# A change to a kernel

A Trainium2 kernel in Tile for eight cores. Each change is traced through the code before it is run; then its result is given, and at the end why.

## The inputs

From the reference program:

~~~python
kernel_name = 'mk_cond_seq_d2_seqx_r4_20015c'
~~~

The reference program's inputs, by name, type and shape, before any split over the cores:

~~~text
x: bfloat16 [8, 512, 288]
cond_1152: bfloat16 [8, 288]
L0_cond_P: bfloat16 [288, 64]
L0_cond_W: bfloat16 [2016, 288]
L0_cond_b: bfloat16 [2016]
L1_cond_w_adaln: bfloat16 [288, 1728]
L1_cond_b_adaln: bfloat16 [1728]
L1_cond_w_qkv: bfloat16 [288, 864]
L1_cond_b_qkv: bfloat16 [864]
L1_cond_w_proj: bfloat16 [288, 288]
L1_cond_b_proj: bfloat16 [288]
L1_cond_w_gate: bfloat16 [288, 4]
L1_cond_w1: bfloat16 [4, 288, 1152]
L1_cond_b1: bfloat16 [4, 1152]
L1_cond_w2: bfloat16 [4, 1152, 288]
L1_cond_b2: bfloat16 [4, 288]
~~~

## The kernel

This version passes the check below. Parts that the changes do not touch are left out, as marked.

~~~python
import numpy as np
from concourse import mybir
import concourse.bass as bass
F = mybir.dt.float32
BF = mybir.dt.bfloat16
H = mybir.dt.float16
I32 = mybir.dt.int32
A = mybir.AluOpType
AF = mybir.ActivationFunctionType
AX = mybir.AxisListType
# ... lines 11 to 21 stand in the diff
    import ml_dtypes
    u = np.triu(np.ones((64, 64)), 1)
    e = np.eye(64)
    c = np.concatenate([e, -u - 0.5 * e, -3.0 * e, u, -0.5 * u, e / 24.0], axis=1).astype(np.float32)
    i = np.arange(64)
    idx = i * (127 - i) // 2 - i
    return np.eye(128).astype(ml_dtypes.bfloat16), c, idx.astype(np.int32).reshape(64, 1)
def kernel(tc, ins, outs):
    nc = tc.nc
    V, S, T, G, SY = nc.vector, nc.scalar, nc.tensor, nc.gpsimd, nc.sync
    inp_, cnp, idxnp = _consts()
    ident_dram = nc.inline_tensor(inp_, name="kident")
    cdram = nc.inline_tensor(cnp, name="kconsts")
    idram = nc.inline_tensor(idxnp, name="kidx")
    mm = T.matmul
    x_in, cond_in = ins["x"], ins["cond_1152"]
    vdram = nc.dram_tensor("vflat", [8, 252], F, kind="Internal")
    with tc.tile_pool(name="res", bufs=1) as res, tc.tile_pool(name="wk", bufs=2) as wk:
# ... lines 40 to 42 left out
        S.dma_start(out=cond_sb[:], in_=cond_in[:, :])
# ... lines 44 to 46 left out
        S.dma_start(out=W_sb[:], in_=ins["L0_cond_W"][:, :].rearrange("(t p) c -> p t c", p=126))
# ... lines 48 to 58 left out
        pid = G.partition_id()
        G.dma_start(out=cown[:], in_=cond_in[bass.ds(pid, 1), :])
# ... lines 61 to 92 left out
        idf = cst[0:64, 0:64]
# ... lines 94 to 104 left out
        identh = res.tile([128, 128], H, name="identh")
        V.tensor_copy(identh[:], identb[:])
        wqk = res.tile([96, 3, 2, 16, 32], BF, name="wqk")
# ... lines 108 to 112 left out
        on = res.tile([128, 4, 288], H, name="on")
        x1 = res.tile([128, 4, 288], F, name="x1")
        modc = res.tile([128, 12], F, name="modc")
        b1c = res.tile([128, 36], F, name="b1c")
        zcol = res.tile([96, 1], F, name="zcol")
        V.memset(zcol[:], 0.0)
        gmsa = res.tile([128, 288], F, name="gmsa")
        gmlp = res.tile([128, 288], F, name="gmlp")
        bcol = res.tile([128, 8], F, name="bcol")
        wpg = res.tile([96, 3, 288], H, name="wpg")
        bpg = res.tile([1, 288], H, name="bpg")
        okq = res.tile([64, 4], F, name="okq")
        oka = res.tile([128, 2], F, name="oka")
        dens = res.tile([128, 4, 4, 4], F, name="dens")
        ones_f = res.tile([128, 1], F, name="ones_f")
# ... lines 128 to 134 stand in the diff
            nb = pool.tile([128, 4], F, name="nb", bufs=1)
            xh = pool.tile([128, 4, 288], H, name="xh", bufs=1)
            for b in range(2):
                for c in (2 * b, 2 * b + 1):
                    V.bn_stats(out=st[:, c, :], in_=x_rot[:, c, :])
                    V.bn_aggr(out=mv[:, c, :], in_=st[:, c, :])
                V.tensor_scalar(out=rs[:, 2 * b:2 * b + 2], in0=mv[:, 2 * b:2 * b + 2, 1], scalar1=1e-6, scalar2=None, op0=A.add)
                G.tensor_tensor(out=rs[:, 2 * b:2 * b + 2], in0=rs[:, 2 * b:2 * b + 2], in1=nhalf[:, 0:2], op=A.pow)
            for b in range(2):
                c0, c1 = 2 * b, 2 * b + 1
                V.scalar_tensor_tensor(out=nb[:, c1:c1 + 1], in0=mv[:, c1, 0:1], scalar=-1.0, in1=rs[:, c1:c1 + 1],
                                       op0=A.mult, op1=A.mult)
# ... lines 147 to 157 stand in the diff
                        S.activation(dst, tp[:, k, :], AF.Identity, scale=modc[0:96, 3 + k:4 + k], bias=modc[0:96, k:k + 1])
                    else:
                        V.tensor_scalar(out=dst, in0=tp[:, k, :], scalar1=modc[0:96, 3 + k:4 + k],
                                        scalar2=modc[0:96, k:k + 1], op0=A.mult, op1=A.add)
        with tc.tile_pool(name="p1", bufs=2) as p1, \
             tc.tile_pool(name="ps1", bufs=1, space=PSUM) as ps1:
            def stt(out, in0, sc_, in1, op1=A.add):
                V.scalar_tensor_tensor(out=out, in0=in0, scalar=sc_, in1=in1, op0=A.mult, op1=op1)
            plan = []
            seq = [0]
            def at(t, fn):
                plan.append((t, seq[0], fn))
                seq[0] += 1
            R = {}
            def silu2(rows, src_t, nm):
                th = p1.tile([rows, 288], F, name=nm + "th", bufs=1)
                S.activation(th[:], src_t[:], AF.Tanh, scale=0.5)
                o = p1.tile([rows, 288], H, name=nm + "o", bufs=1)
                V.scalar_tensor_tensor(out=o[:], in0=th[:], scalar=1.0, in1=src_t[:], op0=A.add, op1=A.mult)
# ... lines 177 to 179 left out
            def v_b():
                wt_ps = ps1.tile([96, 3, 256], BF, name="wt_ps", tag="mi")
# ... lines 182 to 186 left out
                S.copy(WT[:], wt_ps[:, :, 0:252])
                sct_ps = ps1.tile([96, 3, 8], H, name="sct_ps", tag="mi2")
                for k in range(3):
                    T.transpose(out=sct_ps[:, k, :], in_=R["sc"][:, 96 * k:96 * k + 96], identity=identh[0:8, 0:8])
# ... lines 191 to 193 left out
            def v_c():
                v_ps = ps1.tile([8, 252], F, name="v_ps", tag="mi")
                for k in range(3):
                    mm(v_ps[:], lhsT=R["scT"][:, k, :], rhs=R["WT"][:, k, :], start=(k == 0), stop=False)
                mm(v_ps[:], lhsT=twos1[0:1, :], rhs=bL0[:], start=False, stop=True)
                vs = res.tile([8, 252], F, name="vs")
                S.copy(vs[:], v_ps[:])
                R["vs"] = vs
            def v_d():
                with tc.collective(replica_groups=[list(range(8))], shared_outs=[vdram[:, :]], sems=1) as cc:
                    (rs,) = cc.sems
                    inc = cc.remote_dma_broadcast_einops(vdram[:, :], R["vs"][:], remote_sem=rs, rearrange="R S f -> S R f")
                    cc.wait_inc(rs, inc, acquire=[vdram[:, :]])
                Au = p1.tile([64, 64], F, name="Au", bufs=1)
                V.memset(Au[:, 0:1], 0.0)
                G.indirect_dma_start(out=Au[:, 1:64], out_offset=None,
                                     in_=vdram[:, :].rearrange("r (f o) -> (r f) o", o=1),
# ... lines 211 to 224 stand in the diff
                    mm(g_ps[:], lhsT=P_sb[:, c, :], rhs=P_sb[:, c, :], start=(c == 0), stop=(c == 2))
                junk = p1.tile([64, 64], F, name="junk")
                dg = p1.tile([64, 1], F, name="dg", bufs=1)
                V.tensor_tensor_reduce(out=junk[:], in0=g_ps[:], in1=idf, op0=A.mult, op1=A.add,
                                       scale=1.0, scalar=0.0, accum_out=dg[:])
                G_sb = res.tile([64, 64], F, name="G_sb")
                V.tensor_copy(G_sb[:], g_ps[:])
                dsc = p1.tile([64, 1], F, name="dsc", bufs=1)
                G.tensor_tensor(out=dsc[:], in0=dg[:], in1=nhalf[0:64, 0:1], op=A.pow)
                R["G"], R["dsc"] = G_sb, dsc
            def n_pt():
                pt_ps = ps1.tile([64, 288], BF, name="pt_ps", tag="mi2")
# ... lines 237 to 239 left out
                S.copy(PT[:], pt_ps[:])
                R["PT"] = PT
            def n_init():
                dsc = R["dsc"]
                X = p1.tile([64, 64], F, name="X", bufs=3)
                V.tensor_scalar(out=X[:], in0=idf, scalar1=dsc[:, 0:1], scalar2=None, op0=A.mult)
                gd_ps = ps1.tile([64, 64], F, name="gd_ps", tag="ch")
                mm(gd_ps[:], lhsT=R["G"][:], rhs=X[:], start=True, stop=True)
                Msb = p1.tile([64, 64], F, name="Msb", bufs=2)
                V.scalar_tensor_tensor(out=Msb[:], in0=gd_ps[:], scalar=dsc[:, 0:1], in1=idm3, op0=A.mult, op1=A.add)
# ... lines 250 to 252 left out
            def n_h1():
                t_ps = ps1.tile([64, 64], F, name="t_ps", tag="ch")
# ... lines 255 to 257 left out
                m_ps = ps1.tile([64, 64], F, name="m_ps", tag="ch2")
                mm(m_ps[:], lhsT=idf, rhs=idm3, start=True, stop=False)
                R["T"], R["mps"] = T_sb, m_ps
            def n_h2():
                Cm, m_ps = R["C"], R["mps"]
                mm(m_ps[:], lhsT=Cm[:], rhs=R["T"][:], start=False, stop=True)
                x_ps = ps1.tile([64, 64], F, name="x_ps", tag="xp")
# ... lines 265 to 268 left out
                S.copy(Mn[:], m_ps[:])
                Xn = p1.tile([64, 64], F, name="Xn", tag="X", bufs=3)
                S.copy(Xn[:], x_ps[:])
                R["X"], R["C"], R["M"] = Xn, Cn, Mn
            def n_xt(nm):
                def f():
                    xt_ps = ps1.tile([64, 64], F, name=nm + "xt", tag="xp")
                    mm(xt_ps[:], lhsT=R["X"][:], rhs=R["C"][:], start=True, stop=True)
                    XT = p1.tile([64, 64], F, name=nm + "XT", bufs=1)
                    S.copy(XT[:], xt_ps[:])
                    R[nm] = XT
                return f
            def n_w(nm, full):
                def f():
                    XT, PT = R[nm], R["PT"]
                    w_ps = ps1.tile([64, 128], F, name=nm + "w", tag="xp")
                    mm(w_ps[:, 0:64], lhsT=PT[:, 0:64], rhs=XT[:], start=True, stop=True)
                    mm(w_ps[:, 64:128], lhsT=XT[:], rhs=PT[:, 0:64], start=True, stop=True)
                    WWh = p1.tile([64, 128], H, name=nm + "WWh", bufs=1)
                    S.copy(WWh[:], w_ps[:])
                    R[nm + "h"] = WWh
                    if full:
                        WW = p1.tile([64, 128], F, name="WW", bufs=1)
                        S.copy(WW[:], w_ps[:])
                        WWl = p1.tile([64, 128], H, name="WWl", bufs=1)
                        V.tensor_tensor(out=WWl[:], in0=w_ps[:], in1=WWh[:], op=A.subtract)
                        R["WW"], R["WWl"] = WW, WWl
                return f
            at(13.5, n_gram)
            at(14.6, n_pt)
            at(15.3, n_init)
# ... lines 300 to 310 stand in the diff
                G.tensor_tensor(out=d_[:], in0=d_[:], in1=idf, op=A.subtract)
                G.tensor_tensor(out=d_[:], in0=d_[:], in1=d_[:], op=A.mult)
                R["mchk"] = d_
            def n_check2():
                mx_ = p1.tile([64, 1], F, name="mchx", bufs=1)
                V.tensor_reduce(out=mx_[:], in_=R["mchk"][:], axis=AX.X, op=A.add)
                V.tensor_scalar(out=okq[:, 0:1], in0=mx_[:], scalar1=3e-5, scalar2=None, op0=A.is_le)
# ... lines 318 to 340 stand in the diff
                    V.tensor_tensor_reduce(out=jk[:], in0=src[:, 0:64], in1=idf, op0=A.mult, op1=A.add,
                                           scale=0.5, scalar=-0.5, accum_out=v_[:])
                    state["vp"], state["v"] = state.get("v"), v_
                    if last:
                        return
                    dt = H if lowout else F
                    Un = p1.tile([64, 64], dt, name="Un", tag="Un" + str(lowout))
                    V.tensor_tensor(out=Un[:], in0=src[:, 0:64], in1=mU, op=A.mult)
                    hp = p1.tile([64, 1], F, name="hp", tag="hp")
                    V.tensor_scalar(out=hp[:], in0=v_[:], scalar1=-0.5, scalar2=v_[:, 0:1], op0=A.is_ge, op1=A.add)
                    rr = p1.tile([64, 1], F, name="rr", tag="rr")
                    V.reciprocal(rr[:], hp[:])
                    Ln = p1.tile([64, 64], dt, name="Ln", tag="Ln" + str(lowout))
# ... lines 354 to 370 stand in the diff
                Am = p1.tile([64, 64], F, name="Am", bufs=1)
                stt(Am[:], Au[:], 0.5 / (1 << SQ), mU, op1=A.mult)
                V.tensor_copy(w1_sb[0:1, 0, :, 0:1], Au[0:1, 1:5].rearrange("p (e o) -> p e o", o=1))
                V.tensor_copy(w1r[:, 0, 0:1], zcol[:])
                V.tensor_copy(w2_sb[0:1, 0:36:9, 0:1], Au[0:1, 1:5].rearrange("p (e o) -> p e o", o=1))
                for e in range(4):
                    SY.dma_start(out=w1_sb[:, :, e, :], in_=ins["L1_cond_w1"][e, 0:256].rearrange("(k p) n -> p k n", p=128))
                for r in range(3):
                    SY.dma_start(out=w1r[32 * r:32 * r + 32, :, :], in_=ins["L1_cond_w1"][:, 256:288, :].rearrange("e p n -> p e n"))
                for e in range(4):
                    SY.dma_start(out=w2_sb[:, 9 * e:9 * e + 9, :], in_=ins["L1_cond_w2"][e].rearrange("(m p) n -> p m n", p=128))
                at_ps = ps1.tile([64, 64], F, name="at_ps", tag="ex")
                T.transpose(out=at_ps[:], in_=Am[:], identity=idf)
# ... lines 384 to 388 left out
            def e_b():
                B, nB = R["B"], R["nB"]
                B2 = p1.tile([64, 64], F, name="B2", bufs=1)
                e_ps = ps1.tile([64, 128], F, name="e_ps0", tag="ex")
                mm(e_ps[:, 0:64], lhsT=nB[:], rhs=B[:], start=True, stop=True)
                S.copy(B2[:], e_ps[:, 0:64])
                R["B2"] = B2
            def e_c():
                B, B2 = R["B"], R["B2"]
                e_ps = ps1.tile([64, 128], F, name="e_ps1", tag="ex")
# ... lines 399 to 401 left out
                S.copy(B34[:], e_ps[:])
# ... lines 403 to 405 left out
                stt(e0[:], B2[:], 0.5, idf)
                R["B34"], R["q1"], R["e0"] = B34, q1, e0
            def e_d():
# ... lines 409 to 420 left out
                V.tensor_tensor(out=LL[:, 0:64], in0=e0[:], in1=o0[:], op=A.add)
                V.tensor_tensor(out=LL[:, 64:128], in0=e0[:], in1=o0[:], op=A.subtract)
                e_ps = ps1.tile([64, 128], F, name="e_ps2", tag="ex")
                mm(e_ps[:], lhsT=B4, rhs=QQ[:], start=True, stop=True)
                RR = p1.tile([64, 128], F, name="RR", tag="RR")
                V.tensor_tensor(out=RR[:], in0=e_ps[:], in1=LL[:], op=A.add)
                R["RR"] = RR
            def e_q(last):
                def f():
                    RR = R["RR"]
                    e_ps = ps1.tile([64, 128], F, name="e_ps3", tag="ex")
                    mm(e_ps[:, 0:64], lhsT=RR[:, 64:128], rhs=RR[:, 0:64], start=True, stop=True)
                    mm(e_ps[:, 64:128], lhsT=RR[:, 0:64], rhs=RR[:, 64:128], start=True, stop=True)
                    if last:
                        FT = res.tile([64, 64], F, name="FT")
                        V.tensor_tensor(out=FT[:], in0=e_ps[:, 64:128], in1=idf, op=A.subtract)
                        R["FT"] = FT
                    else:
                        RRn = p1.tile([64, 128], F, name="RRn", tag="RR")
# ... lines 440 to 454 stand in the diff
            def a_so2():
                so = R["so"]
                so_ps = ps1.tile([96, 4], F, name="so_ps", tag="mi2")
                for k in range(3):
                    mm(so_ps[:, k:k + 1], lhsT=so[0:1, 96 * k:96 * k + 96], rhs=ones1[0:1, 0:1], start=True, stop=True)
                sO = p1.tile([96, 3], H, name="sO", bufs=1)
                S.activation(sO[:], so_ps[:, 0:3], AF.Copy, scale=0.5)
                sOb = p1.tile([96, 3, 128], H, name="sOb", bufs=1)
                S.copy(sOb[:], sO[:].unsqueeze(2).to_broadcast([96, 3, 128]))
                R["sO"], R["sOb"] = sO, sOb
            def a_bt():
                bc_ps = ps1.tile([128, 8], BF, name="bc_ps", tag="mi2")
                T.transpose(out=bc_ps[:, 0:4], in_=bq_r[:].rearrange("g j d -> g (j d)"), identity=identb[0:4, 0:4])
                T.transpose(out=bc_ps[:, 4:8], in_=bk_r[:].rearrange("g j d -> g (j d)"), identity=identb[0:4, 0:4])
                S.activation(bcol[:, 0:4], bc_ps[:, 0:4], AF.Copy, scale=hd)
                S.copy(bcol[:, 4:8], bc_ps[:, 4:8])
            def a_b1():
                b1_ps = ps1.tile([128, 36], BF, name="b1_ps", tag="mi2")
                T.transpose(out=b1_ps[:], in_=b1_r[:], identity=identb[0:36, 0:36])
                S.copy(b1c[:], b1_ps[:])
            def a_bv():
                bv_ps = ps1.tile([96, 4], F, name="bv_ps", tag="mi2")
# ... lines 477 to 479 left out
                S.copy(bvT[:], bv_ps[:, 0:3])
                R["bvT"] = bvT
            def a_bv2():
                bw_ps = ps1.tile([1, 288], F, name="bw_ps", tag="mi2")
# ... lines 484 to 487 left out
                S.copy(R["bw"][:], bw_ps[:])
            def a_mc(vi, m):
                def f():
                    if "mc" not in R:
                        R["mc"] = ps1.tile([128, 12], F, name="mc_ps", tag="mc")
                    v6 = (0, 1, 3, 4)[vi]
                    ci = 3 * vi + m
                    outs_ = []
                    if vi < 2:
                        outs_ = [(0, 96, 288 * v6 + 96 * m)]
                    elif m < 2:
                        outs_ = [(0, 128, 288 * v6 + 128 * m)]
                    else:
                        outs_ = [(32 * r, 32, 288 * v6 + 256) for r in range(3)]
                    for p0, n, col in outs_:
                        for k in range(3):
                            mm(R["mc"][p0:p0 + n, ci:ci + 1], lhsT=wada[:, k, col:col + n], rhs=R["sO"][:, k:k + 1],
                               start=(k == 0), stop=False)
# ... lines 506 to 519 stand in the diff
                        R["gp"] = ps1.tile([128, 288], F, name="gp", tag="mi")
                    gp = R["gp"]
                    if k < 3:
                        mm(gp[:], lhsT=R["sOb"][:, k, :], rhs=wada[:, k, 288 * v6:288 * v6 + 288], start=(k == 0), stop=False)
                    else:
# ... lines 525 to 547 stand in the diff
                        R["xT"] = p1.tile([96, 3, 512], BF, name="xT", bufs=1)
                    xt = ps1.tile([96, 512], BF, name="xt", tag="mi")
                    for c in range(4):
                        T.transpose(out=xt[:, 128 * c:128 * c + 128], in_=x_sb[:, c, 96 * k:96 * k + 96], identity=identb[:])
                    S.copy(R["xT"][:, k, :], xt[:])
                return f
# ... lines 554 to 560 stand in the diff
                        S.copy(R["Y0"][:], R["yps"][:])
                return f
            def x_z():
                X5b = p1.tile([64, 64], H, name="X5b", bufs=1)
                S.copy(X5b[:], R["wb"][:])
                z_ps = ps1.tile([64, 512], F, name="z_ps", tag="mi2")
                mm(z_ps[:], lhsT=X5b[:], rhs=R["Y0"][:], start=True, stop=True)
                zT = p1.tile([64, 512], H, name="zT", bufs=1)
                S.copy(zT[:], z_ps[:])
                R["zT"] = zT
            def x_u():
                ut_ps = ps1.tile([64, 288], F, name="ut_ps", tag="mi2")
                mm(ut_ps[:], lhsT=R["wb"][:], rhs=R["PT"][:], start=True, stop=True)
                UT = p1.tile([64, 288], H, name="UT", bufs=1)
# ... lines 575 to 588 stand in the diff
                sg0 = p1.tile([64, 1], F, name="sg0", bufs=1)
                sg = p1.tile([64, 1], F, name="sg", bufs=1)
                V.tensor_scalar(out=sg0[:], in0=state["v"][:], scalar1=-0.5, scalar2=-2.0, op0=A.is_ge, op1=A.mult)
# ... lines 592 to 605 stand in the diff
                V.tensor_scalar(out=dv[:, 1:2], in0=state["v"][:], scalar1=0.5, scalar2=None, op0=A.add)
                V.tensor_tensor(out=dv[:], in0=dv[:], in1=dv[:], op=A.mult)
                V.tensor_scalar(out=dv[:, 0:1], in0=dv[:, 0:1], scalar1=9.0, scalar2=1e-13, op0=A.mult, op1=A.add)
                V.tensor_tensor(out=okq[:, 1:2], in0=dv[:, 1:2], in1=dv[:, 0:1], op=A.is_gt)
            def a_wp():
# ... lines 611 to 618 stand in the diff
                    fn()
        fr_pool.__exit__(None, None, None)
        def exact_rotation(pf, psf):
            big = 1e15
            Wm = pf.tile([64, 128], F, name="Wm")
            Uf = pf.tile([64, 64], F, name="Uf")
            Lf = pf.tile([64, 64], F, name="Lf")
            tm = pf.tile([64, 64], F, name="tm")
            vf = pf.tile([64, 1], F, name="vf")
            hf = pf.tile([64, 1], F, name="hf")
            rf = pf.tile([64, 1], F, name="rf")
            def clamp(out, in_):
                V.tensor_scalar(out=out, in0=in_, scalar1=big, scalar2=-big, op0=A.min, op1=A.max)
            def sweeps(shift):
                V.memset(Uf[:], 0.0)
                V.memset(Lf[:], 0.0)
                with tc.For_i(0, 66, 1):
                    s_ps = psf.tile([64, 128], F, name="sf")
                    mm(s_ps[:], lhsT=idf, rhs=Wm[:], start=True, stop=False)
                    mm(s_ps[:, 0:64], lhsT=Lf[:], rhs=Uf[:], start=False, stop=False)
                    mm(s_ps[:, 64:128], lhsT=Uf[:], rhs=Lf[:], start=False, stop=True)
                    V.tensor_tensor_reduce(out=tm[:], in0=s_ps[:, 0:64], in1=idf, op0=A.mult, op1=A.add,
                                           scale=0.5, scalar=(-0.5 if shift else 0.0), accum_out=vf[:])
                    if shift:
                        V.tensor_scalar(out=hf[:], in0=vf[:], scalar1=-0.5, scalar2=vf[:, 0:1], op0=A.is_ge, op1=A.add)
# ... lines 644 to 647 left out
                    clamp(Uf[:], s_ps[:, 0:64])
                    V.tensor_tensor(out=Uf[:], in0=Uf[:], in1=mU, op=A.mult)
                    V.tensor_scalar(out=Lf[:], in0=s_ps[:, 64:128], scalar1=rf[:, 0:1], scalar2=None, op0=A.mult)
                    clamp(Lf[:], Lf[:])
                    V.tensor_tensor(out=Lf[:], in0=Lf[:], in1=mL, op=A.mult)
            V.tensor_copy(Wm[:, 0:64], R["G"][:])
            V.tensor_copy(Wm[:, 64:128], R["G"][:])
# ... lines 655 to 657 left out
            G.tensor_tensor(out=dsf[:], in0=dsf[:], in1=nhalf[0:64, 0:1], op=A.pow)
# ... lines 659 to 663 left out
            V.tensor_tensor(out=Y[:], in0=Lf[:], in1=idf, op=A.add)
            K, KT = Lf, pf.tile([64, 64], F, name="KT0")
            product(Lf[:], idf, KT[:])
            for n in range(5):
# ... lines 668 to 674 left out
                V.tensor_tensor(out=Y[:], in0=t_ps[:], in1=Y[:], op=A.add)
            Xf = pf.tile([64, 64], F, name="Xf")
            XT = pf.tile([64, 64], F, name="XTf")
            product(Y[:], idf, Xf[:])
            V.tensor_scalar(out=Xf[:], in0=Xf[:], scalar1=dsf[:, 0:1], scalar2=None, op0=A.mult)
            product(Xf[:], idf, XT[:])
# ... lines 681 to 685 left out
            V.tensor_scalar(out=sg[:], in0=sg[:], scalar1=1.0, scalar2=None, op0=A.add)
# ... lines 687 to 698 left out
            fv_ps = psf.tile([64, 288], F, name="uf")
            mm(fv_ps[:], lhsT=FTs[:], rhs=UT[:], start=True, stop=True)
            FV = pf.tile([64, 288], H, name="FVf")
            V.tensor_scalar(out=FV[:], in0=fv_ps[:], scalar1=sg[:, 0:1], scalar2=None, op0=A.mult)
            for c in range(4):
                r_ps = psf.tile([128, 288], F, name="rf_", bufs=2)
                mm(r_ps[:], lhsT=zT[:, 128 * c:128 * c + 128], rhs=FV[:], start=True, stop=True)
                V.tensor_tensor(out=x_rot[:, c, :], in0=r_ps[:], in1=x_sb[:, c, :], op=A.add)
        PO = {"m": dict(offset=0), "n": dict(offset=14336)}
        def k_proj(g, hT, psp, tag, bufs, **kw):
            kp = psp.tile([128, 512], F, name="kp", tag=tag, bufs=bufs, **PO.get(tag, {}))
            for k in range(3):
                mm(kp[:], lhsT=wqk[:, k, 1, 4 * g:4 * g + 4, :].rearrange("p j d -> p (j d)"), rhs=hT[:, k, :],
                   start=(k == 0), stop=(k == 2))
            V.tensor_scalar(out=k_sb[:, g, :], in0=kp[:], scalar1=bcol[:, 4 + g:5 + g], scalar2=None, op0=A.add)
        def q_proj(g, h, psp, tag, bufs, on_act=False):
            qp = psp.tile([128, 256], F, name="qp", tag=tag, bufs=bufs, **PO.get(tag, {}))
            for k in range(3):
                mm(qp[:], lhsT=wqk[:, k, 0, 4 * g:4 * g + 4, :].rearrange("p j d -> p (j d)"), rhs=hT[:, k, 256 * h:256 * h + 256],
                   start=(k == 0), stop=(k == 2))
            dst = q_sb[:, g, 256 * h:256 * h + 256]
            if on_act:
                S.activation(dst, qp[:], AF.Identity, scale=hd, bias=bcol[:, g:g + 1])
            else:
                V.tensor_scalar(out=dst, in0=qp[:], scalar1=hd, scalar2=bcol[:, g:g + 1], op0=A.mult, op1=A.add)
        def v_proj(c, psp, tag, bufs):
            vp = psp.tile([128, 288], F, name="vp", tag=tag, bufs=bufs, **PO.get(tag, {}))
# ... lines 726 to 741 left out
        def proj_a(h, psp, tag, bufs):
            tp = psp.tile([96, 3, 256], H, name="tpo", tag=tag, bufs=bufs, **PO.get(tag, {}))
            for c in range(2):
                for k in range(3):
                    T.transpose(out=tp[:, k, 128 * c:128 * c + 128], in_=on[:, 2 * h + c, 96 * k:96 * k + 96], identity=identh[:])
            V.tensor_copy(oT[:], tp[:])
        def proj_b(h, c, psp, tag, bufs):
            pp = psp.tile([128, 288], F, name="pp", tag=tag, bufs=bufs, **PO.get(tag, {}))
# ... lines 750 to 752 left out
            V.tensor_tensor(out=x1[:, 2 * h + c, :], in0=pp[:], in1=x_rot[:, 2 * h + c, :], op=A.add)
# ... lines 754 to 764 left out
        def ln2_a(h):
# ... lines 766 to 769 left out
            V.tensor_scalar(out=rs2[:, b:b + 2], in0=mv2[:, b:b + 2, 1], scalar1=1e-6, scalar2=None, op0=A.add)
            G.tensor_tensor(out=rs2[:, b:b + 2], in0=rs2[:, b:b + 2], in1=nhalf[:, 0:2], op=A.pow)
# ... lines 772 to 774 left out
        def ln2_b(h, psp, tag, bufs):
            tp = psp.tile([128, 3, 256], H, name="tph", tag=tag, bufs=bufs, **PO.get(tag, {}))
            for c in range(2):
                for k in range(2):
                    T.transpose(out=tp[:, k, 128 * c:128 * c + 128], in_=xh2[:, 2 * h + c, 128 * k:128 * k + 128], identity=identh[:])
                for r in range(3):
                    T.transpose(out=tp[32 * r:32 * r + 32, 2, 128 * c:128 * c + 128], in_=xh2[:, 2 * h + c, 256:288], identity=identh[:])
            for k in range(2):
                V.tensor_scalar(out=hA[h][:, k, :], in0=tp[:, k, :], scalar1=modc[:, 9 + k:10 + k],
                                scalar2=modc[:, 6 + k:7 + k], op0=A.mult, op1=A.add)
            V.tensor_scalar(out=hR[h][:], in0=tp[0:96, 2, :], scalar1=modc[0:96, 11:12], scalar2=modc[0:96, 8:9],
                            op0=A.mult, op1=A.add)
        def gate_a(h, psp, tag, bufs, pool):
            lg_ps = psp.tile([128, 2, 4], F, name="lg_ps", tag=tag, bufs=bufs, **PO.get(tag, {}))
# ... lines 789 to 801 left out
            S.activation(th[:], df[:], AF.Tanh, scale=0.5)
# ... lines 803 to 810 left out
            V.tensor_scalar(out=g1[:], in0=th[:], scalar1=0.5, scalar2=0.5, op0=A.mult, op1=A.add)
            V.tensor_scalar(out=g2[:], in0=th[:], scalar1=-0.5, scalar2=0.5, op0=A.mult, op1=A.add)
            V.tensor_tensor(out=m1[:], in0=m1[:], in1=g1[:].to_broadcast(bc4), op=A.mult)
            V.tensor_tensor(out=m2[:], in0=m2[:], in1=g2[:].to_broadcast(bc4), op=A.mult)
            V.tensor_tensor(out=cw[:, b:b + 2, :], in0=m1[:], in1=m2[:], op=A.add)
# ... lines 816 to 818 left out
        def gate_b(h, cwb, psp, tag, bufs, pool):
            ct_ps = psp.tile([4, 256], BF, name="ct_ps", tag=tag, bufs=bufs, **PO.get(tag, {}))
# ... lines 821 to 825 left out
        def gate_c(h, c, cwT, psp, tag, bufs):
            bp = psp.tile([128, 288], F, name="bp", tag=tag, bufs=bufs, **PO.get(tag, {}))
# ... lines 828 to 833 left out
        def moe(h, psp, units, hooks={}):
            def w1(e, t):
                hps = [psp.tile([128, 512], F, name="hp_", bufs=5, offset=4096)[:, 0:256] for _ in range(3)]
# ... lines 837 to 844 left out
                for r in range(3):
                    m = 3 * t + r
                    S.activation(hids[e][:, m, :], hps[r], AF.Gelu_apprx_tanh, bias=b1c[:, 9 * e + m:9 * e + m + 1])
            def w2(e, c):
                cc_ = 2 * h + c
                ep = psp.tile([128, 512], F, name="ep", bufs=2, offset=0)[:, 0:288]
# ... lines 851 to 854 left out
                if e < 3:
                    V.scalar_tensor_tensor(out=a_, in0=ep, scalar=cw[:, cc_, e:e + 1], in1=a_, op0=A.mult, op1=A.add)
                if e == 2:
                    V.tensor_tensor(out=a_, in0=a_, in1=gmlp[:], op=A.mult)
                    V.tensor_tensor(out=a_, in0=a_, in1=x1[:, cc_, :], op=A.add)
                if e == 3:
                    V.scalar_tensor_tensor(out=last[c][:], in0=ep, scalar=cw[:, cc_, 3:4], in1=gmlp[:], op0=A.mult, op1=A.mult)
                    V.tensor_tensor(out=ysend[cc_][:], in0=last[c][:], in1=a_, op=A.add)
            for i, (kind, e, n) in enumerate(units):
                (w1 if kind == "w1" else w2)(e, n)
                for hk in hooks.get(i, ()):
                    hk()
        last = [res.tile([128, 288], F, name=f"last{c}") for c in range(2)]
        flag = res.tile([1, 1], I32, name="flag")
        moe_engines = {ET.PE, ET.Activation, ET.DVE}
        with tc.tile_pool(name="ps3", bufs=1, space=PSUM) as ps3, tc.tile_pool(name="p3", bufs=1) as p3, \
# ... lines 871 to 912 left out
            for n, (h, g, kp) in enumerate(groups):
                cur = nxt
                for jp in range(2):
                    pt = p3.tile([128, 2, 2, 256], BF, name="pt", bufs=14)
                    S.activation(pt[:], cur[jp][:], AF.Exp)
# ... lines 918 to 920 left out
                for fn in extras.get(n, ()):
                    fn()
            do_pv(1, 3)
        def flags(psp, tag, bufs, pool):
# ... lines 925 to 929 left out
            V.tensor_tensor_reduce(out=lo_t[:], in0=lo_t[:], in1=hi_t[:], op0=A.mult, op1=A.add,
                                   scale=1.0, scalar=0.0, accum_out=oka[:, 0:1])
            fl_ps = psp.tile([128, 1], F, name="fl_ps", tag=tag, bufs=bufs, **PO.get(tag, {}))
            mm(fl_ps[:], lhsT=oka[:, 0:1].to_broadcast([128, 128]), rhs=ones_f[:], start=True, stop=False)
            mm(fl_ps[:], lhsT=okq[:, 0:1].to_broadcast([64, 128]), rhs=ones_f[0:64, :], start=False, stop=False)
            mm(fl_ps[:], lhsT=okq[:, 1:2].to_broadcast([64, 128]), rhs=ones_f[0:64, :], start=False, stop=True)
# ... lines 936 to 938 left out
        def exchange_flags():
            with tc.collective(replica_groups=[list(range(8))], shared_outs=[fall[:]], sems=1) as cc:
                cc.remote_dma_broadcast_einops(fall[:], fmine[:], remote_sem=cc.sems[0], repeat="R p f -> S p R f")
# ... lines 942 to 945 left out
        def send(cs, evs, ysend):
            with tc.collective(replica_groups=[list(range(8))], shared_outs=[evs[c][:] for c in cs], sems=len(cs)) as cc:
                for i, c in enumerate(cs):
                    cc.remote_dma_broadcast_einops(evs[c][:], ysend[c][:], remote_sem=cc.sems[i], repeat="R p f -> S p R f")
# ... lines 950 to 952 left out
        with tc.tile_pool(name="ps5", bufs=1, space=PSUM) as ps5, tc.tile_pool(name="p5", bufs=1) as p5, \
# ... lines 954 to 969 left out
        with tc.tile_pool(name="ps6", bufs=1, space=PSUM) as ps6:
# ... lines 971 to 974 left out
        with tc.If(bad > 0):
            with tc.tile_pool(name="pf", bufs=1) as pf:
                with tc.tile_pool(name="psf", bufs=1, space=PSUM) as psf:
                    exact_rotation(pf, psf)
                with tc.tile_pool(name="psg", bufs=1, space=PSUM) as psg:
                    layernorm1(pf, psg, ("qk", "qk"))
                    mt = pf.tile([128, 4, 128], H, name="mt")
                    G.memset(mt[:], 0.0)
                    for c in range(4):
                        v_proj(c, psg, "qk", 1)
                    for g in range(4):
# ... lines 986 to 995 left out
                        for qc in range(4):
                            mm(mp[:, 128 * qc:128 * qc + 128], lhsT=mt[:, qc, :], rhs=identh[:], start=True, stop=True)
                        qa = pf.tile([128, 512], H, name="qa")
                        V.tensor_tensor(out=qa[:], in0=mp[:], in1=q_sb[:, g, :], op=A.add)
                        fpt = {}
                        ops = [psg.tile([128, 2, 4, 20], F, name=f"opf{h}") for h in range(2)]
                        for jp in range(2):
                            for kc in range(4):
# ... lines 1004 to 1009 left out
                                S.activation(pt[:], sT[:], AF.Exp)
# ... lines 1011 to 1020 left out
                with tc.tile_pool(name="psh", bufs=1, space=PSUM) as psh:
# ... lines 1022 to 1034 left out
~~~

## The check

Each version is built for the chip and then run in the instruction-level simulator with its race detector on. The run must end, and the outputs must be finite and agree with the reference within bounds. A version can fail by a data race, a semaphore race, a deadlock, NaN or inf, wrong values, a read of memory that it has not written, or a refusal by the build. The simulator fills memory that was never written with NaN and refuses most reads of bytes that still belong to an earlier tile. Tile gives a tile its slot at its first write; tiles of one tag take their slots in the order in which the code first writes them, while other ready work may be reordered; a deadlock over slots is found when the kernel is built.

## Change 1, to the kernel above

~~~diff
--- before.py
+++ after.py
@@ -11,11 +11,12 @@
 PSUM = bass.MemoryType.PSUM
 C8 = ("core_a", "core_b", "hbm")
 NEWTON = 5
-PRE = 5
-N16 = 5
+PRE = 3
+N16 = 7
 N32 = 2
 SQ = 7
 SHIFT = 40.0
+SWEEP = 1.45
 def input_shard_spec():
     return {"x": (C8, None, None), "L0_cond_W": (C8, None), "L0_cond_b": (C8,)}
 def _consts():
@@ -128,7 +129,7 @@
         V.memset(ones_f[:], 1.0)
         hd = 18.0 ** -0.5
         ET = mybir.EngineType
-        def layernorm1(pool, psp, tags):
+        def layernorm1(pool, psp, tags, mods=None):
             st = pool.tile([128, 4, 6], F, name="st", bufs=1)
             mv = pool.tile([128, 4, 2], F, name="mv", bufs=1)
             rs = pool.tile([128, 4], F, name="rs", bufs=1)
@@ -147,11 +148,15 @@
                 V.tensor_scalar(out=xh[:, c0, :], in0=x_rot[:, c0, :], scalar1=mv[:, c0, 0:1], scalar2=rs[:, c0:c0 + 1],
                                 op0=A.subtract, op1=A.mult)
                 S.activation(xh[:, c1, :], x_rot[:, c1, :], AF.Identity, scale=rs[:, c1:c1 + 1], bias=nb[:, c1:c1 + 1])
+            if mods:
+                mods(0)
             for b in range(2):
                 tp = psp.tile([96, 3, 256], H, name=f"tp{b}", tag=tags[b])
                 for c in range(2):
                     for k in range(3):
                         T.transpose(out=tp[:, k, 128 * c:128 * c + 128], in_=xh[:, 2 * b + c, 96 * k:96 * k + 96], identity=identh[:])
+                if mods and b == 1:
+                    mods(1)
                 for k in range(3):
                     dst = hT[:, k, 256 * b:256 * b + 256]
                     if b == 0:
@@ -211,14 +216,18 @@
                                      in_offset=bass.IndirectOffsetOnAxis(ap=idx[:, 0:1], axis=0),
                                      bounds_check=2015 - 62)
                 R["Au"] = Au
-                G.memset(wqk[:], 0.0)
                 for k in range(3):
                     G.tensor_copy(wqk[:, k, :, :, 0:18], wqkv[:, k, 0:576].rearrange("p (t h d) -> p t h d", t=2, h=16))
+            def p_early():
+                G.memset(wqk[:], 0.0)
+            def p_late():
                 G.memset(va[:], 1.0)
+            at(10.5, p_early)
             at(11.0, v_a)
             at(11.2, v_b)
             at(14.0, v_c)
             at(15.9, v_d)
+            at(26.5, p_late)
             def n_gram():
                 g_ps = ps1.tile([64, 64], F, name="g_ps", tag="ch")
                 for c in range(3):
@@ -300,11 +309,11 @@
             t = 16.3
             for it in range(NEWTON - 1):
                 if it == 2:
-                    at(t - 0.1, n_xt("wa"))
-                    at(t + 0.5, n_w("wa", False))
+                    at(t - 0.05, n_xt("wa"))
+                    at(t + 0.7, n_w("wa", False))
                 at(t, n_h1)
-                at(t + 0.85, n_h2)
-                t += 1.75
+                at(t + 0.8, n_h2)
+                t += 1.65
             def n_check():
                 d_ = p1.tile([64, 64], F, name="mchk", bufs=1)
                 G.tensor_tensor(out=d_[:], in0=R["M"][:], in1=idm3, op=A.subtract)
@@ -318,23 +327,32 @@
             at(t + 0.6, n_check)
             at(t, n_xt("wb"))
             at(t + 0.7, n_w("wb", True))
-            t_w = t + 1.5
+            t_w = 25.6
             state = {}
-            def sweep(key, lowout, last=False):
+            def start_w(key):
+                state["n"] = state.get("n", 0) + 1
+                tag = "sw" if key == "wah" or state["n"] % 2 else "xp"
+                s_ps = ps1.tile([64, 128], F, name="s_ps", tag=tag)
+                if key == "WW":
+                    mm(s_ps[:], lhsT=idf, rhs=R["WW"][:], start=True, stop=False)
+                else:
+                    mm(s_ps[:], lhsT=identh[0:64, 0:64], rhs=R[key][:], start=True, stop=False)
+                    if key == "wbh":
+                        mm(s_ps[:], lhsT=identh[0:64, 0:64], rhs=R["WWl"][:], start=False, stop=False)
+                state["s_ps"] = s_ps
+            def sweep(key, lowout, last=False, ahead=None):
                 def f():
                     if not state:
                         src = R[key]
                     else:
-                        s_ps = ps1.tile([64, 128], F, name="s_ps", tag="sw")
-                        if key == "WW":
-                            mm(s_ps[:], lhsT=idf, rhs=R["WW"][:], start=True, stop=False)
-                        else:
-                            mm(s_ps[:], lhsT=identh[0:64, 0:64], rhs=R[key][:], start=True, stop=False)
-                            if key == "wbh":
-                                mm(s_ps[:], lhsT=identh[0:64, 0:64], rhs=R["WWl"][:], start=False, stop=False)
+                        if "s_ps" not in state:
+                            start_w(key)
+                        s_ps = state.pop("s_ps")
                         Ln, Un = state["L"], state["U"]
                         mm(s_ps[:, 0:64], lhsT=Ln[:], rhs=Un[:], start=False, stop=False)
                         mm(s_ps[:, 64:128], lhsT=Un[:], rhs=Ln[:], start=False, stop=True)
+                        if ahead:
+                            start_w(ahead)
                         src = s_ps
                     v_ = p1.tile([64, 1], F, name="v_", tag="v_", bufs=3)
                     jk = p1.tile([64, 64], F, name="junk2", tag="junk")
@@ -354,17 +372,17 @@
                     V.scalar_tensor_tensor(out=Ln[:], in0=src[:, 64:128], scalar=rr[:, 0:1], in1=mL, op0=A.mult, op1=A.mult)
                     state["L"], state["U"] = Ln, Un
                 return f
-            ts = 16.3 + 2 * 1.75 + 1.6
+            ts = 21.0
             for i in range(PRE):
-                at(ts, sweep("wah", True))
-                ts += 1.5
+                at(ts, sweep("wah", True, ahead="wah" if 0 < i < PRE - 1 else None))
+                ts += 1.55
             ts = max(ts, t_w)
             for i in range(N16):
-                at(ts, sweep("wbh", i < N16 - 1))
-                ts += 1.5
+                at(ts, sweep("wbh", i < N16 - 1, ahead="wbh" if i < N16 - 1 else "WW"))
+                ts += SWEEP
             for i in range(N32):
-                at(ts, sweep("WW", False, last=(i == N32 - 1)))
-                ts += 1.9
+                at(ts, sweep("WW", False, last=(i == N32 - 1), ahead="WW" if i < N32 - 1 else None))
+                ts += SWEEP + 0.6
             t_s = ts
             def e_a():
                 Au = R["Au"]
@@ -440,15 +458,15 @@
                         S.copy(RRn[:], e_ps[:])
                         R["RR"] = RRn
                 return f
-            te = 23.8
+            te = 23.4
             at(te, e_a)
             at(te + 0.9, e_b)
-            at(te + 1.7, e_c)
-            at(te + 2.8, e_d)
-            te += 4.6
+            at(te + 1.8, e_c)
+            at(te + 3.0, e_d)
+            te = 28.0
             for q in range(SQ):
                 at(te, e_q(q == SQ - 1))
-                te += 1.1
+                te += SWEEP
             def a_so():
                 so = silu2(1, cown, "so")
                 R["so"] = so
@@ -506,14 +524,25 @@
                         mm(R["mc"][p0:p0 + n, ci:ci + 1], lhsT=bada_1[0:1, col:col + n], rhs=ones1[0:1, 0:1],
                            start=False, stop=True)
                 return f
-            def a_mod():
-                mc = R["mc"]
-                V.tensor_copy(modc[0:96, 0:3], mc[0:96, 0:3])
-                V.tensor_scalar(out=modc[0:96, 3:6], in0=mc[0:96, 3:6], scalar1=1.0, scalar2=None, op0=A.add)
-                V.tensor_copy(modc[:, 6:8], mc[:, 6:8])
-                V.tensor_copy(modc[0:96, 8:9], mc[0:96, 8:9])
-                V.tensor_scalar(out=modc[:, 9:11], in0=mc[:, 9:11], scalar1=1.0, scalar2=None, op0=A.add)
-                V.tensor_scalar(out=modc[0:96, 11:12], in0=mc[0:96, 11:12], scalar1=1.0, scalar2=None, op0=A.add)
+            def mods(stage):
+                mc = R.get("mc")
+                if stage == 0:
+                    for vi in range(2):
+                        for m in range(3):
+                            a_mc(vi, m)()
+                    mc = R["mc"]
+                    S.copy(modc[0:96, 0:3], mc[0:96, 0:3])
+                    S.activation(modc[0:96, 3:6], mc[0:96, 3:6], AF.Identity, bias=ones_f[0:96, 0:1])
+                else:
+                    del R["mc"]
+                    for vi in range(2, 4):
+                        for m in range(3):
+                            a_mc(vi, m)()
+                    mc = R["mc"]
+                    S.copy(modc[:, 6:8], mc[:, 6:8])
+                    S.copy(modc[0:96, 8:9], mc[0:96, 8:9])
+                    S.activation(modc[:, 9:11], mc[:, 9:11], AF.Identity, bias=ones_f[:, 0:1])
+                    S.activation(modc[0:96, 11:12], mc[0:96, 11:12], AF.Identity, bias=ones_f[0:96, 0:1])
             def a_g(v6, gt, k):
                 def f():
                     if k == 0:
@@ -525,23 +554,17 @@
                         mm(gp[:], lhsT=ones1[0:1, :], rhs=bada_1[0:1, 288 * v6:288 * v6 + 288], start=False, stop=True)
                         S.copy(gt[:], gp[:])
                 return f
-            at(16.0, a_so)
-            at(17.0, a_so2)
-            at(19.0, a_bt)
-            at(19.2, a_b1)
-            at(19.25, a_bv)
-            at(23.0, a_bv2)
-            tf = 22.0
-            for vi in range(4):
-                for m in range(3):
-                    at(tf, a_mc(vi, m))
-                    tf += 0.5
-            at(tf + 1.0, a_mod)
-            tg = tf + 0.5
+            at(20.0, a_so)
+            at(25.0, a_so2)
+            at(25.9, a_bt)
+            at(27.2, a_b1)
+            at(28.7, a_bv)
+            at(30.1, a_bv2)
+            tg = 29.0
             for v6, gt in ((2, gmsa), (5, gmlp)):
                 for k in range(4):
                     at(tg, a_g(v6, gt, k))
-                    tg += 0.6
+                    tg += SWEEP / 2
             def x_t(k):
                 def f():
                     if k == 0:
@@ -554,7 +577,7 @@
             def x_y(k):
                 def f():
                     if k == 0:
-                        R["yps"] = ps1.tile([64, 512], F, name="y_ps", tag="mi2")
+                        R["yps"] = ps1.tile([64, 512], F, name="y_ps", tag="ch")
                     mm(R["yps"][:], lhsT=P_sb[:, k, :], rhs=R["xT"][:, k, :], start=(k == 0), stop=(k == 2))
                     if k == 2:
                         R["Y0"] = res.tile([64, 512], H, name="Y0")
@@ -575,14 +598,14 @@
                 S.copy(UT[:], ut_ps[:])
                 R["UT"] = UT
             for k in range(3):
-                at(17.5 + 0.9 * k, x_t(k))
-                at(19.3 + 0.9 * k, x_y(k))
-            at(t_w + 1.0, x_z)
-            at(t_w + 2.5, x_u)
+                at((22.4, 24.0, 24.2)[k], x_t(k))
+                at((26.0, 27.3, 28.8)[k], x_y(k))
+            at(31.5, x_z)
+            at(33.0, x_u)
             def x_pre():
                 R["rps"] = []
                 for c in range(4):
-                    r_ps = ps1.tile([128, 288], F, name="r_ps", tag=("ch", "ch2", "xp", "mi2")[c])
+                    r_ps = ps1.tile([128, 288], F, name="r_ps", tag=("ch", "ch2", "mi2", "mi")[c])
                     mm(r_ps[:], lhsT=identb[:], rhs=x_sb[:, c, :], start=True, stop=False)
                     R["rps"].append(r_ps)
             def x_rotate():
@@ -592,14 +615,14 @@
                 FTs = p1.tile([64, 64], H, name="FTs", bufs=1)
                 stt(FTs[:], R["FT"][:], sg0[:, 0:1], R["FT"][:])
                 V.tensor_scalar(out=sg[:], in0=sg0[:], scalar1=1.0, scalar2=None, op0=A.add)
-                fv_ps = ps1.tile([64, 288], F, name="fv_ps", tag="mi")
+                fv_ps = ps1.tile([64, 288], F, name="fv_ps", tag="sw")
                 mm(fv_ps[:], lhsT=FTs[:], rhs=R["UT"][:], start=True, stop=True)
                 FV = p1.tile([64, 288], H, name="FV", bufs=1)
                 V.tensor_scalar(out=FV[:], in0=fv_ps[:], scalar1=sg[:, 0:1], scalar2=None, op0=A.mult)
                 for c in range(4):
                     mm(R["rps"][c][:], lhsT=R["zT"][:, 128 * c:128 * c + 128], rhs=FV[:], start=False, stop=True)
                     S.copy(x_rot[:, c, :], R["rps"][c][:])
-                layernorm1(p1, ps1, ("sw", "ex"))
+                layernorm1(p1, ps1, ("xp", "ex"), mods)
                 n_check2()
                 dv = p1.tile([64, 2], F, name="dv", bufs=1)
                 V.tensor_tensor(out=dv[:, 0:1], in0=state["v"][:], in1=state["vp"][:], op=A.subtract)
@@ -611,8 +634,8 @@
                 for k in range(3):
                     G.tensor_tensor(out=wpg[:, k, :], in0=wproj[:, k, :], in1=gmsa[0:96, :], op=A.mult)
                 G.tensor_tensor(out=bpg[:], in0=R["bw"][:], in1=gmsa[0:1, :], op=A.mult)
-            at(t_w + 3.4, x_pre)
-            at(max(t_s, te) + 0.5, x_rotate)
+            at(max(tg, 35.0) + 0.6, x_pre)
+            at(max(t_s, te) + 0.2, x_rotate)
             at(tg + 2.0, a_wp)
             with tc.manual_schedule(engines={ET.PE, ET.Activation, ET.DVE, ET.Pool}):
                 for _, _, fn in sorted(plan, key=lambda p: (p[0], p[1])):
~~~

### Trace

1. Hunks in order.
 - Constants: `PRE` 5→3, `N16` 5→7, new `SWEEP = 1.45`.
 - `layernorm1` gains `mods`, called as `mods(0)` before the transposes and `mods(1)` after those of b=1.
 - Pool memsets: `wqk` moves to `p_early` (10.5), `va` to `p_late` (26.5).
 - Newton times: step 1.65, `n_xt`/`n_w` of "wa" moved, `t_w = 25.6`.
 - `start_w` opens the next sweep's PSUM group early, in tag "sw" or "xp".
 - Sweep and `e_*` times change.
 - `a_mod` becomes `mods`: two "mc" tiles in turn, read by ScalarE.
 - `a_*` and `x_*` times change. `y_ps` goes mi2→ch, `r_ps` of c=2,3 goes xp/mi2→mi2/mi, `fv_ps` mi→sw, the first layernorm tile sw→xp.

2. Times by hand. Newton t is 16.3, 17.95, 19.6, 21.25, ending at 22.9. For it=2: `n_xt("wa")` 19.55, `n_h1` 19.6, `n_w("wa")` 20.3, `n_h2` 20.4. The "wb" pair is at 22.9 and 23.6, `n_check` at 23.5. The wah sweeps are at 21.0, 22.55, 24.1, leaving ts=25.65. The wbh sweeps are at 25.65, 27.1, 28.55, 30.0, 31.45, 32.9, 34.35. WW is at 35.8 and 37.85, so t_s=39.9. The `e_q` steps run from 28.0 to 36.7, te=38.15. Gates run from 29.0 to 34.075, tg=34.8. `x_pre` is at 35.6, `a_wp` at 36.8, `x_rotate` at 40.1.

3. Producers before consumers? `R["wah"]` is set at 20.3, first used at 21.0. `R["X"]` and `R["C"]` at 19.55 come from the `n_h2` at 18.75. `wbh`, `WW`, `WWl` are set at 23.6, used at 25.65 and later. `n_check` reads `R["M"]` from 22.05. `R["xT"]` is filled at 22.4, 24.0, 24.2 and read at 26.0, 27.3, 28.8. `sO`/`sOb` (25.0) precede the gates (29.0) and `mods`. `R["bw"]` (30.1) and both gates precede `a_wp`. `Y0` (28.8) precedes `x_z` (31.5). No key is read before it is set.

4. Sweep trips. Sweep 0 finds `state` empty and reads `R["wah"]`; its `ahead` is None. Sweep 1 lacks "s_ps" and calls `start_w("wah")`: n=1, sw. Its `ahead` is "wah" since 0<1<2: n=2, sw again. Sweep 2 pops that one and opens nothing. The first wbh sweep opens n=3 (sw) and then n=4 (xp). The chain alternates: n=5 sw, 6 xp, 7 sw, 8 xp, 9 sw. The seventh wbh sweep uses n=9 and opens "WW" n=10 (xp). WW0 uses xp and opens n=11 (sw); WW1 uses sw. Each `state.pop` matches one `start_w`, with the key of its sweep.

5. Sweep 1 has two "sw" tiles with one slot: does the second wait for ever? The TensorE order is `mm(s_ps[:, 64:128], ..., stop=True)`, then the identity matmul of the new tile. That matmul needs the old tile's release, which needs the VectorE reads traced after it (`jk`, `Un`, `Ln`). Those reads need only the old matmuls and earlier VectorE work, and no later TensorE instruction touches the old tile. The manual order lists engines, and with a queue order per engine VectorE proceeds and frees the slot. The wait ends. How the builder would treat a total order over all engines does not appear in the printed lines; some doubt remains there.

6. Is another xp or sw tile first written while an opened s_ps waits for its closing matmul? That would block TensorE on itself. From 22.55 to 24.1 the open tile is in sw, while xp serves `n_xt` and `n_w` of "wb". The first xp group opens at 25.65, after `w_ps` at 23.6. From there to 37.85 the only xp and sw users are sweeps, since `x_pre` no longer uses xp. Within a trip, for example at 28.55, n=5 in sw is closed before n=6 opens in xp, whose previous tile n=4 was read by VectorE at 27.1. `fv_ps` (sw) and `tp0` (xp) come at 40.1, after both last sweeps. No cycle.

7. Other long-held tiles. `y_ps` holds ch from 26.0 to 28.8; the last Newton ch tile is at 21.25. `gp` holds mi from 29.0 to 31.175, then 31.9 to 34.075; `xt` ended at 24.2. mi2 serves 25.0, 25.9, 27.2, 28.7, 30.1, 31.5, 33.0, each closed in its own step. `x_pre` takes ch, ch2, mi2, mi at 35.6, after all of these, and nothing asks for them before `x_rotate`. ex is last used at 36.7, before `tp1`. Closed.

8. Bank sizes. `y_ps` is 512 fp32 = 2048 bytes, exactly one bank. `tp` is 3·256·2 = 1536 bytes and `r_ps` 1152. The tags stay mi, mi2, ch, ch2, xp, sw, ex, mc: eight banks.

9. Accumulation bits. The Trainium skill's PSUM page says that a `first_mm` matmul clears the bits of its whole bank in the quadrants it writes. Could an early-opened group be cleared before it is closed? The early group and the running one lie in different banks after n=3. For n=1 and n=2 the new start waits for the old tile's reads. The `mc` columns share a bank, but each column runs k=0..2 and its bias matmul before the next starts, and clearing leaves finished data in place. Sums are right.

10. `mods`. Stage 0 creates "mc", writes columns 0..5 on partitions 0..95, and reads `mc[0:96, 0:3]` and `mc[0:96, 3:6]`: covered. Stage 1 deletes the entry and a fresh tile takes the same slot after ScalarE's two reads. ScalarE issues those before its `tp0` activations, so TensorE's wait ends. Columns 6,7,9,10 are written on 128 partitions; 8 and 11 on 0..95 through three 32-row pieces, matching the reads. `AF.Identity` with `bias=ones_f` computes in+1; the ScalarE page gives func(scale·in+bias) with a [P,1] bias, and ScalarE may read PSUM. `ones_f` is set by `V.memset(ones_f[:], 1.0)`. Columns 0..5 of `modc` are written before the layernorm outputs read them; 6..11 are used only in `ln2_b`. The fallback call passes no `mods` and finds `modc` full.

11. Moved memsets. `p_early` writes `wqk` at 10.5, before the `G.tensor_copy` into it at 15.9, both on Pool over the same partitions. `va` is set to 1.0 at 26.5, and the printed use, `v_proj`, is called after the plan. Its body is left out, but its call sites come later. Nothing printed writes `va` earlier.

12. Dtypes and convergence. The last wah sweep yields fp16 `L`/`U` for wbh; the seventh wbh sweep yields fp32 ones for WW. Total sweeps stay 3+7+2 = 12, with more on the refined start. `vp` and `v` are the last two of three slots. The convergence test over them still feeds `okq`, so a poor result would take the exact path.

13. Weighing. No fault was found. The riskiest new access is the second "wah" tile opened in sw ahead of the reads of the first; it closes because `if ahead: start_w(ahead)` follows the old tile's last TensorE matmul, leaving only VectorE reads to free the slot. The residual risk is a slot deadlock reported by the build. The forecast is a pass.

Verdict before the run: it passes the check (chance of passing: 80 in 100).

### Result

The version passed the check.

## Why change 1 passed

A near version deadlocked:

~~~text
concourse.bass_interp.DeadlockException: Deadlock detected!
Tile b1_ps_509 (needed by I-510, InstMatmult from kernel.py::491) is waiting for a slot of tag 'mi2' of pool 'ps1' (bufs=1); all of that tag's slots are held by y_ps_474.
If the tiles on a line above must be live at the same time, raise bufs= for their tag or give some of them another tag.
Core 0, ins I-511, InstTensorCopy from kernel.py::492 deadlocked waiting for instruction I-510, InstMatmult from kernel.py::491 to complete in instruction I-511
Core 0, ins I-512, InstMatmult from kernel.py::581 deadlocked waiting for instruction I-510, InstMatmult from kernel.py::491 to start in instruction I-512
[cut]
~~~

From that version to this one:

~~~diff
--- before.py
+++ after.py
@@ -578,5 +578,5 @@
                 def f():
                     if k == 0:
-                        R["yps"] = ps1.tile([64, 512], F, name="y_ps", tag="mi2")
+                        R["yps"] = ps1.tile([64, 512], F, name="y_ps", tag="ch")
                     mm(R["yps"][:], lhsT=P_sb[:, k, :], rhs=R["xT"][:, k, :], start=(k == 0), stop=(k == 2))
                     if k == 2:
~~~

The place most easily broken is `y_ps`. `x_y(0)` opens its group at 26.0, `x_y(1)` adds to it at 27.3, and `x_y(2)` closes and copies it at 28.8. For that whole span the tile keeps the only slot of its tag.

The new times put two other single-slot "mi2" tiles inside the span: `at(27.2, a_b1)` and `at(28.7, a_bv)`. The line that keeps this right is `R["yps"] = ps1.tile([64, 512], F, name="y_ps", tag="ch")`. No other "ch" tile falls there: the last Newton one is `t_ps` of the `n_h1` at 21.25, and `x_pre` takes "ch" at 35.6.

The near version differs in that line alone, with `tag="mi2"`. Its message says `b1_ps_509` waits for the "mi2" slot held by `y_ps_474`. The transpose into `b1_ps` (I-510) stands in TensorE's fixed order before the later `x_y` matmuls, among them I-512 (line 581, the `mm` line in the diff above), that must finish `y_ps` before it can be released. I-510 waits for the slot, the slot waits for those matmuls, and they wait behind I-510.

The rule comes from the message and from `tc.manual_schedule` in the code. The build reports this cycle, so no program reaches a chip.

The trace in hindsight. The forecast was right. Step 7 decided it: it gave `y_ps` "ch from 26.0 to 28.8" and placed the last Newton "ch" tile at 21.25, which recounts correctly. It listed 27.2 and 28.7 as "mi2" steps but did not say that they would have blocked the old tag. Step 13 named the second "sw" tile as riskiest; the run clears it, but the near version shows `y_ps` was the sharper spot. The pass also settles step 5's doubt about a total order over the engines, for this build. Step 11's words on `va` leaned on the left-out body of `v_proj`. Step 12's claim that a poor result would take the exact path leaned on left-out flag lines.

To carry over. When times in a manual schedule move, list for each single-slot PSUM tag the span from a tile's first matmul to its last matmul, and check that no other tile of that tag is first written inside the span on the same in-order engine. Reads left to another engine may follow, as they do for the second "sw" tile, if they wait for nothing behind that write.
